# Attention pass: the matmuls that spread the per-head shares are split into two groups with separate PSUM banks and semaphores, and the copy of the carry shares into SBUF moves into the following trip

A Trainium2 kernel in raw Bass, reviewed for correctness before it was run.

## The reference

~~~python
import numpy as np
import jax
import jax.numpy as jnp
def _softmax(x, axis=-1):
    return jax.nn.softmax(x, axis=axis)
def _gelu(x):
    return jax.nn.gelu(x, approximate=True)
def _silu(x):
    return jax.nn.silu(x)
def _sigmoid(x):
    return jax.nn.sigmoid(x)
def _layernorm(x, axis=-1, eps=1e-05):
    m = jnp.mean(x, axis=axis, keepdims=True)
    v = jnp.var(x, axis=axis, keepdims=True)
    return (x - m) / jnp.sqrt(v + eps)
def _scatter_add(tgt, idx, src, axis=0):
    return tgt.at[idx].add(src)
def _segment_sum(src, seg, n):
    return jax.ops.segment_sum(src, seg, n)
kernel_name = 'mk_gnn_ffn_d2_gnn_r16_b7a4e7'
def setup_inputs(seed: int=0):
    np.random.seed(seed)
    _w = jnp.asarray
    def _rec_inputs():
        import jax
        import jax.numpy as jnp
        _gk = jax.random.key(seed)
        x = -0.0003713 + 1 * jax.random.normal(jax.random.fold_in(_gk, 1), (6250, 256), jnp.float32)
        src = jax.random.randint(jax.random.fold_in(_gk, 2), (100000,), 0, 6250, jnp.int32)
        dst = jax.random.randint(jax.random.fold_in(_gk, 3), (100000,), 0, 6250, jnp.int32)
        _o = jnp.argsort(dst, stable=True)
        src = src[_o]
        dst = dst[_o]
        edge_attr_64 = -9.77346e-05 + 0.999888 * jax.random.normal(jax.random.fold_in(_gk, 12), (100000, 64), jnp.float32)
        return (x, src, dst, edge_attr_64)
    x, src, dst, edge_attr_64 = _rec_inputs()
    def _L0_gnn_setup():
        import jax, jax.numpy as jnp
        import numpy as np
        N_NODES = 3125
        N_EDGES = 50000
        IN_DIM = 256
        E_DIM = 64
        N_HEADS = 8
        OUT_DIM = 32
        NEG_SLOPE = 0.2
        key = jax.random.key(seed)
        ks = jax.random.split(key, 10)
        return {'feat': jax.random.normal(ks[0], (N_NODES, IN_DIM), dtype=jnp.float32), 'edge_attr': jax.random.normal(ks[1], (N_EDGES, E_DIM), dtype=jnp.float32), 'src': jax.random.randint(ks[2], (N_EDGES,), 0, N_NODES, dtype=jnp.int32), 'dst': jax.random.randint(ks[3], (N_EDGES,), 0, N_NODES, dtype=jnp.int32), 'W_fc': jax.random.normal(ks[4], (IN_DIM, N_HEADS * OUT_DIM), dtype=jnp.float32) * (1.0 / np.sqrt(IN_DIM)), 'W_e': jax.random.normal(ks[5], (E_DIM, N_HEADS * OUT_DIM), dtype=jnp.float32) * (1.0 / np.sqrt(E_DIM)), 'attn_h': jax.random.normal(ks[6], (N_HEADS, OUT_DIM), dtype=jnp.float32) * 0.1, 'attn_e': jax.random.normal(ks[7], (N_HEADS, OUT_DIM), dtype=jnp.float32) * 0.1, 'attn_t': jax.random.normal(ks[8], (N_HEADS, OUT_DIM), dtype=jnp.float32) * 0.1, 'bias': jnp.zeros((N_HEADS, OUT_DIM), dtype=jnp.float32)}
    _L0_gnn_all = _L0_gnn_setup()
    _L0_gnn_in = {k: v for k, v in _L0_gnn_all.items() if k in ('W_fc', 'W_e', 'attn_h', 'attn_e', 'attn_t', 'bias')}
    del _L0_gnn_all
    def _L0_ffn_setup():
        import jax, jax.numpy as jnp
        import numpy as np
        B, A = (256, 8)
        IN, OUT = (256, 256)
        SH1, SH2 = (256, 128)
        EH1, EH2 = (128, 64)
        E, TOPK = (4, 2)
        def _shared_mlp(x, W1, b1, W2, b2, W3, b3):
            h = jax.nn.relu(x @ W1 + b1)
            h = jax.nn.relu(h @ W2 + b2)
            return h @ W3 + b3
        def _experts_mlp(x, eW1, eb1, eW2, eb2, eW3, eb3):
            h = jax.nn.relu(jnp.einsum('baf,efh->ebah', x, eW1) + eb1[:, None, None, :])
            h = jax.nn.relu(jnp.einsum('ebah,ehg->ebag', h, eW2) + eb2[:, None, None, :])
            o = jnp.einsum('ebag,ego->ebao', h, eW3) + eb3[:, None, None, :]
            return jnp.moveaxis(o, 0, -1)
        key = jax.random.key(seed)
        ks = jax.random.split(key, 16)
        s = 0.05
        return {'x': jax.random.normal(ks[0], (B, A, IN), jnp.float32), 'sW1': jax.random.normal(ks[1], (IN, SH1), jnp.float32) * s, 'sb1': jnp.zeros((SH1,), jnp.float32), 'sW2': jax.random.normal(ks[2], (SH1, SH2), jnp.float32) * s, 'sb2': jnp.zeros((SH2,), jnp.float32), 'sW3': jax.random.normal(ks[3], (SH2, OUT), jnp.float32) * s, 'sb3': jnp.zeros((OUT,), jnp.float32), 'eW1': jax.random.normal(ks[4], (E, IN, EH1), jnp.float32) * s, 'eb1': jnp.zeros((E, EH1), jnp.float32), 'eW2': jax.random.normal(ks[5], (E, EH1, EH2), jnp.float32) * s, 'eb2': jnp.zeros((E, EH2), jnp.float32), 'eW3': jax.random.normal(ks[6], (E, EH2, OUT), jnp.float32) * s, 'eb3': jnp.zeros((E, OUT), jnp.float32), 'gW': jax.random.normal(ks[7], (IN, E), jnp.float32) * s, 'gb': jnp.zeros((E,), jnp.float32)}
    _L0_ffn_all = _L0_ffn_setup()
    _L0_ffn_in = {k: v for k, v in _L0_ffn_all.items() if k in ('sW1', 'sb1', 'sW2', 'sb2', 'sW3', 'sb3', 'eW1', 'eb1', 'eW2', 'eb2', 'eW3', 'eb3', 'gW', 'gb')}
    del _L0_ffn_all
    def _L1_gnn_setup():
        import jax, jax.numpy as jnp
        import numpy as np
        N_NODES = 4096
        N_EDGES = 65536
        HEADS = 4
        HEAD_DIM = 64
        DIM = 256
        BN_EPS = 1e-05
        key = jax.random.key(seed)
        k1, k2, k3, k4 = jax.random.split(key, 4)
        features = jax.random.normal(k1, (N_NODES, DIM), dtype=jnp.float32)
        src = jax.random.randint(k2, (N_EDGES,), 0, N_NODES, dtype=jnp.int64)
        dst = jax.random.randint(k3, (N_EDGES,), 0, N_NODES, dtype=jnp.int64)
        W_src = jax.random.normal(k4, (DIM, HEADS * HEAD_DIM), dtype=jnp.float32) * (1.0 / np.sqrt(DIM))
        gamma = jnp.ones((DIM,), dtype=jnp.float32)
        beta = jnp.zeros((DIM,), dtype=jnp.float32)
        return {'features': features, 'src': src, 'dst': dst, 'W_src': W_src, 'gamma': gamma, 'beta': beta}
    _L1_gnn_all = _L1_gnn_setup()
    _L1_gnn_in = {k: v for k, v in _L1_gnn_all.items() if k in ('W_src', 'gamma', 'beta')}
    del _L1_gnn_all
    def _L1_ffn_setup():
        import jax, jax.numpy as jnp
        import numpy as np
        B, K, D = (512, 16, 256)
        E = 32
        H = int(D * 0.25)
        key = jax.random.key(seed)
        ks = jax.random.split(key, 7)
        d_rs = D ** (-0.5)
        h_rs = H ** (-0.5)
        x = jax.random.normal(ks[0], (B, K, D), dtype=jnp.float32)
        router_w = jax.random.uniform(ks[1], (E, D), jnp.float32, -d_rs, d_rs)
        router_b = jax.random.uniform(ks[2], (E,), jnp.float32, -d_rs, d_rs)
        W1 = jax.random.uniform(ks[3], (E, D, H), jnp.float32, -h_rs, h_rs)
        b1 = jax.random.uniform(ks[4], (E, H), jnp.float32, -h_rs, h_rs)
        W2 = jax.random.uniform(ks[5], (E, H, D), jnp.float32, -d_rs, d_rs)
        b2 = jax.random.uniform(ks[6], (E, D), jnp.float32, -d_rs, d_rs)
        return {'x': x, 'router_w': router_w, 'router_b': router_b, 'W1': W1, 'b1': b1, 'W2': W2, 'b2': b2}
    _L1_ffn_all = _L1_ffn_setup()
    _L1_ffn_in = {k: v for k, v in _L1_ffn_all.items() if k in ('router_w', 'router_b', 'W1', 'b1', 'W2', 'b2')}
    del _L1_ffn_all
    return {'x': x, 'src': src, 'dst': dst, 'edge_attr_64': edge_attr_64, 'L0_gnn_W_fc': _L0_gnn_in['W_fc'], 'L0_gnn_W_e': _L0_gnn_in['W_e'], 'L0_gnn_attn_h': _L0_gnn_in['attn_h'], 'L0_gnn_attn_e': _L0_gnn_in['attn_e'], 'L0_gnn_attn_t': _L0_gnn_in['attn_t'], 'L0_gnn_bias': _L0_gnn_in['bias'], 'L0_ffn_sW1': _L0_ffn_in['sW1'], 'L0_ffn_sb1': _L0_ffn_in['sb1'], 'L0_ffn_sW2': _L0_ffn_in['sW2'], 'L0_ffn_sb2': _L0_ffn_in['sb2'], 'L0_ffn_sW3': _L0_ffn_in['sW3'], 'L0_ffn_sb3': _L0_ffn_in['sb3'], 'L0_ffn_eW1': _L0_ffn_in['eW1'], 'L0_ffn_eb1': _L0_ffn_in['eb1'], 'L0_ffn_eW2': _L0_ffn_in['eW2'], 'L0_ffn_eb2': _L0_ffn_in['eb2'], 'L0_ffn_eW3': _L0_ffn_in['eW3'], 'L0_ffn_eb3': _L0_ffn_in['eb3'], 'L0_ffn_gW': _L0_ffn_in['gW'], 'L0_ffn_gb': _L0_ffn_in['gb'], 'L1_gnn_W_src': _L1_gnn_in['W_src'], 'L1_gnn_gamma': _L1_gnn_in['gamma'], 'L1_gnn_beta': _L1_gnn_in['beta'], 'L1_ffn_router_w': _L1_ffn_in['router_w'], 'L1_ffn_router_b': _L1_ffn_in['router_b'], 'L1_ffn_W1': _L1_ffn_in['W1'], 'L1_ffn_b1': _L1_ffn_in['b1'], 'L1_ffn_W2': _L1_ffn_in['W2'], 'L1_ffn_b2': _L1_ffn_in['b2']}
def reference(x, src, dst, edge_attr_64, L0_gnn_W_fc, L0_gnn_W_e, L0_gnn_attn_h, L0_gnn_attn_e, L0_gnn_attn_t, L0_gnn_bias, L0_ffn_sW1, L0_ffn_sb1, L0_ffn_sW2, L0_ffn_sb2, L0_ffn_sW3, L0_ffn_sb3, L0_ffn_eW1, L0_ffn_eb1, L0_ffn_eW2, L0_ffn_eb2, L0_ffn_eW3, L0_ffn_eb3, L0_ffn_gW, L0_ffn_gb, L1_gnn_W_src, L1_gnn_gamma, L1_gnn_beta, L1_ffn_router_w, L1_ffn_router_b, L1_ffn_W1, L1_ffn_b1, L1_ffn_W2, L1_ffn_b2):
    import jax
    import jax.numpy as jnp
    def _L0_gnn_ref(feat, edge_attr, src, dst, W_fc, W_e, attn_h, attn_e, attn_t, bias):
        import jax, jax.numpy as jnp
        import numpy as np
        N_NODES = 3125
        N_EDGES = 50000
        IN_DIM = 256
        E_DIM = 64
        N_HEADS = 8
        OUT_DIM = 32
        NEG_SLOPE = 0.2
        N = feat.shape[0]
        H, D = attn_h.shape
        ft = (feat @ W_fc).reshape(N, H, D)
        eh = jnp.einsum('nhd,hd->nh', ft, attn_h)
        et = jnp.einsum('nhd,hd->nh', ft, attn_t)
        fe = (edge_attr @ W_e).reshape(-1, H, D)
        ee = jnp.einsum('ehd,hd->eh', fe, attn_e)
        e = jax.nn.leaky_relu(eh[src] + ee + et[dst], negative_slope=NEG_SLOPE)
        e_max = jax.ops.segment_max(e, dst, num_segments=N)
        e_max = jax.lax.stop_gradient(jnp.where(jnp.isfinite(e_max), e_max, 0.0))
        ex = jnp.exp(e - e_max[dst])
        denom = jax.ops.segment_sum(ex, dst, num_segments=N)
        a = ex / denom[dst]
        msg = ft[src] * a[:, :, None]
        rst = jax.ops.segment_sum(msg, dst, num_segments=N)
        rst = rst + bias[None, :, :]
        return rst.reshape(N, H * D)
    def _L0_ffn_ref(x, sW1, sb1, sW2, sb2, sW3, sb3, eW1, eb1, eW2, eb2, eW3, eb3, gW, gb):
        import jax, jax.numpy as jnp
        import numpy as np
        B, A = (256, 8)
        IN, OUT = (256, 256)
        SH1, SH2 = (256, 128)
        EH1, EH2 = (128, 64)
        E, TOPK = (4, 2)
        def _shared_mlp(x, W1, b1, W2, b2, W3, b3):
            h = jax.nn.relu(x @ W1 + b1)
            h = jax.nn.relu(h @ W2 + b2)
            return h @ W3 + b3
        def _experts_mlp(x, eW1, eb1, eW2, eb2, eW3, eb3):
            h = jax.nn.relu(jnp.einsum('baf,efh->ebah', x, eW1) + eb1[:, None, None, :])
            h = jax.nn.relu(jnp.einsum('ebah,ehg->ebag', h, eW2) + eb2[:, None, None, :])
            o = jnp.einsum('ebag,ego->ebao', h, eW3) + eb3[:, None, None, :]
            return jnp.moveaxis(o, 0, -1)
        all_out = _experts_mlp(x, eW1, eb1, eW2, eb2, eW3, eb3)
        shared = _shared_mlp(x, sW1, sb1, sW2, sb2, sW3, sb3)
        gates = jax.nn.softmax(x @ gW + gb, axis=-1)
        topv, topi = jax.lax.top_k(gates, TOPK)
        topw = jax.nn.softmax(topv, axis=-1)
        sel = jnp.take_along_axis(all_out, topi[:, :, None, :], axis=-1)
        gated = jnp.sum(sel * topw[:, :, None, :], axis=-1)
        return shared + gated
    def _L1_gnn_ref(features, src, dst, W_src, gamma, beta):
        import jax, jax.numpy as jnp
        import numpy as np
        N_NODES = 4096
        N_EDGES = 65536
        HEADS = 4
        HEAD_DIM = 64
        DIM = 256
        BN_EPS = 1e-05
        n = features.shape[0]
        feat_src = (features @ W_src).reshape(n, HEADS, HEAD_DIM)
        msgs = feat_src[src]
        sums = jax.ops.segment_sum(msgs, dst, num_segments=n)
        deg = jax.ops.segment_sum(jnp.ones((msgs.shape[0],), dtype=features.dtype), dst, num_segments=n)
        rst = sums / jnp.maximum(deg, 1.0)[:, None, None]
        rst = rst + features.reshape(n, HEADS, HEAD_DIM)
        x = rst.reshape(n, DIM)
        mean = jnp.mean(x, axis=0)
        var = jnp.mean(jnp.square(x - mean), axis=0)
        x = (x - mean) * jax.lax.rsqrt(var + BN_EPS) * gamma + beta
        return jax.nn.relu(x)
    def _L1_ffn_ref(x, router_w, router_b, W1, b1, W2, b2):
        import jax, jax.numpy as jnp
        import numpy as np
        B, K, D = (512, 16, 256)
        E = 32
        H = int(D * 0.25)
        xf = x.reshape(-1, D)
        logits = xf @ router_w.T + router_b
        idx = jnp.argmax(logits, axis=-1)
        w1t = jnp.take(W1, idx, axis=0)
        h = jnp.einsum('nd,ndh->nh', xf, w1t) + jnp.take(b1, idx, axis=0)
        h = jax.nn.relu(h)
        w2t = jnp.take(W2, idx, axis=0)
        out = jnp.einsum('nh,nhd->nd', h, w2t) + jnp.take(b2, idx, axis=0)
        out = jax.nn.relu(out)
        return out.reshape(x.shape)
    x = x + _L0_gnn_ref(_layernorm(x, axis=-1), edge_attr_64, src, dst, L0_gnn_W_fc, L0_gnn_W_e, L0_gnn_attn_h, L0_gnn_attn_e, L0_gnn_attn_t, L0_gnn_bias)
    x = x + _L0_ffn_ref(_layernorm(x, axis=-1)[None], L0_ffn_sW1, L0_ffn_sb1, L0_ffn_sW2, L0_ffn_sb2, L0_ffn_sW3, L0_ffn_sb3, L0_ffn_eW1, L0_ffn_eb1, L0_ffn_eW2, L0_ffn_eb2, L0_ffn_eW3, L0_ffn_eb3, L0_ffn_gW, L0_ffn_gb)[0]
    x = x + _L1_gnn_ref(_layernorm(x, axis=-1), src, dst, L1_gnn_W_src, L1_gnn_gamma, L1_gnn_beta)
    x = x + _L1_ffn_ref(_layernorm(x, axis=-1)[None], L1_ffn_router_w, L1_ffn_router_b, L1_ffn_W1, L1_ffn_b1, L1_ffn_W2, L1_ffn_b2)[0]
    return x
_drawn_inputs = setup_inputs
def setup_inputs(seed=0):
    import zlib
    import numpy as np
    out = dict(_drawn_inputs(seed))
    spreads = {'L0_gnn_bias': (0.0, 0.1),
     'L0_ffn_sb1': (0.0, 0.33),
     'L0_ffn_sb2': (0.0, 0.1),
     'L0_ffn_sb3': (0.0, 0.1),
     'L0_ffn_eb1': (0.0, 0.656),
     'L0_ffn_eb2': (0.0, 0.378),
     'L0_ffn_eb3': (0.0, 0.1),
     'L0_ffn_gb': (0.0, 0.327),
     'L1_gnn_gamma': (1.0, 0.2),
     'L1_gnn_beta': (0.0, 0.1)}
    factors = {'L1_ffn_b1': 8.0, 'L1_ffn_b2': 3.833}
    for name, (base, spread) in spreads.items():
        noise = np.random.default_rng([zlib.crc32(name.encode()), seed]).standard_normal(out[name].shape)
        drawn = base * np.exp(spread * noise) if base else spread * noise
        out[name] = jnp.asarray(drawn.astype(out[name].dtype))
    for name, factor in factors.items():
        out[name] = (out[name] * factor).astype(out[name].dtype)
    return out
~~~

## The kernel before

This version passed the check below.

Parts that the change does not touch are left out, as marked.

~~~python
from contextlib import ExitStack, contextmanager
import concourse.bass as bass
from concourse import mybir
fp32 = mybir.dt.float32
bf16 = mybir.dt.bfloat16
i32 = mybir.dt.int32
u32 = mybir.dt.uint32
ALU = mybir.AluOpType
ACT = mybir.ActivationFunctionType
AX = mybir.AxisListType
P = 125
N, E, D = 6250, 100000, 256
NT = N // P
ES = E // P
KD = D // 128
H0, HD = 8, 32
DE = 64
NG, SH1, SH2, EH1, EH2 = 4, 256, 128, 128, 64
NE, EH = 32, 64
HB = NE * EH // 128
NR = N + P
QB = 100
UT = 16
EPS = 1e-5
SLOPE = 0.2
LOW = -1.0e30
SKIP = 4000000
GT = 2
GC = GT * P
# ... lines 30 to 47 left out
def program(nc, x, src, dst, edge_attr, W_fc, W_e, attn_h, attn_e, attn_t, bias, sW1, sb1, sW2, sb2, sW3, sb3,
            eW1, eb1, eW2, eb2, eW3, eb3, gW, gb, W_src, gamma, beta, router_w, router_b, W1, b1, W2, b2, out):
    ctx = ExitStack()
    def dram(name, shape, dt=fp32):
        return nc.dram_tensor(name, shape, dt, kind="Internal").ap()
    FT = dram("ft_rows", (N, D + H0))
    ETD = dram("et_rows", (N, H0))
    STARTD = dram("et_at_starts", (E, H0))
    PRED = dram("score_parts", (E, H0))
    CONTD = dram("edge_goes_on", (E,))
    RANKD = dram("edge_rank", (E,))
    RSUMD = dram("sums_by_rank", (N, D))
    XND = dram("normed_rows", (N, D))
    with ctx:
        def sb(stack, name, shape, dt=fp32):
            return stack.enter_context(nc.sbuf_tensor(name, shape, dt))
        def ps(stack, name, shape, dt=fp32):
            return stack.enter_context(nc.psum_tensor(name, shape, dt))
        current = []
        def sem(name):
            current[-1][1].append(current[-1][0].enter_context(nc.semaphore(name)))
            return current[-1][1][-1]
        def gather_sem(name):
            return ctx.enter_context(nc.semaphore(name))
# ... lines 72 to 85 left out
        pace = {e: ctx.enter_context(nc.semaphore(f"pace_{e}")) for e in ("pe", "act", "dve", "pool", "sp")}
        MEAN = sb(ctx, "MEAN", [P, NT])
        RSTD = sb(ctx, "RSTD", [P, NT])
        ST = sb(ctx, "ST", [P, NT * 6])
# ... lines 90 to 94 left out
        DEG = sb(ctx, "DEG", [P, NT])
        RDEG = sb(ctx, "RDEG", [P, NT])
        FIRSTI = sb(ctx, "FIRSTI", [P, NT], i32)
        RANKI = sb(ctx, "RANKI", [P, NT], i32)
        SRCT = sb(ctx, "SRCT", [P, ES], i32)
        RELT = sb(ctx, "RELT", [P, ES])
        BASEI = sb(ctx, "BASEI", [1, ES], i32)
        def xt(i):
            return X[:, ds(i * D, D)]
        with phase(), ExitStack() as s:
            X = sb(s, "X0", [P, NT * D])
# ... lines 106 to 110 left out
        with phase(), ExitStack() as s:
            ACC = sb(s, "ACC0", [128, KD * NR])
            attend(nc, sb, ps, sem, sems, pace, FT, PRED, CONTD, ident, iota, SRCT, RELT, BASEI, ACC)
            rank_rows(nc, sb, ps, sem, sems, pace, "a", ident, None, ACC, RSUMD)
        X = sb(ctx, "X", [P, NT * D])
# ... lines 116 to 120 left out
        with phase(), ExitStack() as s:
            norm_stats(nc, sb, sem, "c", X, ST, MEAN, RSTD, epsc)
            store_normed(nc, sb, sem, sems, pace, X, MEAN, RSTD, XND)
            ACC = sb(s, "ACC1", [128, KD * NR])
# ... lines 125 to 151 left out
def norm_stats(nc, sb, sem, tag, X, ST, MEAN, RSTD, epsc, rows=False):
    stats_done, sd_done = sem(f"stats_done_{tag}"), sem(f"sd_done_{tag}")
    with ExitStack() as s:
        MV = sb(s, f"MV{tag}", [P, NT, 2])
        SD = sb(s, f"SD{tag}", [P, NT])
# ... lines 157 to 176 left out
def embed_nodes(nc, sb, ps, sem, sems, pace, x, W_fc, attn_h, attn_t, X, ST, MEAN, RSTD, ident, epsc, FT, ETD):
    x_in, w_in = sem("x_in"), sem("w_in")
    with ExitStack() as s:
        W = sb(s, "Wext", [128, KD, D + 2 * H0])
        AH = sb(s, "AH", [128, D])
        AT = sb(s, "ATb", [128, D])
        TMP = sb(s, "Wtmp", [128, D])
# ... lines 184 to 205 left out
        WX = D + 2 * H0
# ... lines 207 to 272 left out
def prepare_edges(nc, sb, ps, sem, sems, pace, src, dst, edge_attr, W_e, attn_e, ident, iota, below,
                  ETD, STARTD, PRED, CONTD, RANKD, DEG, RDEG, FIRSTI, RANKI, SRCT, RELT, BASEI):
    C = 16
    NCH = ES // C
    with ExitStack() as s:
        V = sb(s, "V", [P, ES * H0])
        F = sb(s, "F", [P, ES * H0])
        DX = sb(s, "DX", [P, ES + 2])
        DXI = sb(s, "DXI", [P, ES + 2], i32)
        ZB = sb(s, "ZB", [128, 128], bf16)
        with ExitStack() as t:
            QI = sb(t, "QI", [QB, ES // QB, P], i32)
            QF = sb(t, "QF", [QB, ES // QB, P])
# ... lines 286 to 289 left out
            DA = sb(t, "DA", [P, ES])
            DB = sb(t, "DB", [P, ES])
            WE = sb(t, "WE", [128, D])
            AE = sb(t, "AE", [128, D])
            VB = sb(t, "VB", [128, 2 * H0])
            pQ = ps(t, "pQ", [128, 512])
            pE = [ps(t, f"pE{k}", [128, 512]) for k in range(2)]
            pX = [ps(t, f"pX{k}", [128, 512]) for k in range(2)]
# ... lines 298 to 301 left out
            with nc.Block() as block:
# ... lines 303 to 316 left out
                def _(dve):
# ... lines 318 to 340 left out
                    for b in range(ES // QB):
                        dve.wait_ge(qt, b + 1)
                        nc.vector.tensor_copy(SRCT[:, b * QB:(b + 1) * QB], pQ[0:P, 0:QB]).then_inc(qc, 1)
                @block.tensor
                def _(pe):
                    pe.wait_ge(prep, 2)
                    for b in range(ES // QB):
                        if b:
                            pe.wait_ge(qc, b)
                        nc.tensor.transpose(pQ[0:P, 0:QB], QF[:, b, :], ident[0:QB, 0:QB]).then_inc(qt, 1)
            e_in, e_free = sems("attr_in", 2), sems("attr_free", 2)
            tr, cp = sems("attr_T", 2), sems("attr_Tcopied", 2)
# ... lines 353 to 415 left out
            INC = sb(t, "INC", [P, 2, NT])
            NEQ = sb(t, "NEQ", [P, NT])
            UN = sb(t, "UN", [P, NT])
            TOT = sb(t, "TOT", [P, 2])
            with nc.Block() as block:
                @block.vector
                def _(dve):
# ... lines 423 to 439 left out
                    for n, to in enumerate((FIRSTI, RANKI)):
                        nc.vector.scalar_tensor_tensor(to[:, :], INC[:, n, :], pQ[0:P, n:n + 1], UN[:, :], ALU.add, ALU.add)
                @block.tensor
                def _(pe):
                    pe.wait_ge(tot, 1)
                    for n in range(2):
                        last = nc.tensor.matmul(pQ[0:P, n:n + 1], below[0:P, 0:P], TOT[:, n:n + 1], start=True, stop=True)
                    last.then_inc(pre, 1)
        st_et = sem.gather("et_loaded")[0]
        with ExitStack() as t:
            ETS = sb(t, "ETS", [P, NT * H0])
            K = 10
# ... lines 452 to 472 left out
        with ExitStack() as t:
            CONT = sb(t, "CONT", [P, ES])
            RK = sb(t, "RK", [P, ES])
            ONE = sb(t, "ONE", [P, ES])
            C0 = sb(t, "C0", [P, H0])
            OFF = sb(t, "OFF", [P, 1])
            TOTR = sb(t, "TOTR", [P, 1])
            RQ = sb(t, "RQ", [QB, ES // QB, P])
            OFFQ = sb(t, "OFFQ", [QB, ES // QB])
            BASEF = sb(t, "BASEF", [1, ES])
# ... lines 483 to 547 left out
def attend(nc, sb, ps, sem, sems, pace, FT, PRED, CONTD, ident, iota, SRCT, RELT, BASEI, ACC):
    NCH = ES // UT
    SL = 3
    HT = UT // 2
    RW = D + H0
    with ExitStack() as s:
        G = [sb(s, f"G{k}", [P, UT, RW]) for k in range(SL)]
        idx = [sb(s, f"aidx{k}", [P, UT], i32) for k in range(SL)]
        HOT = [sb(s, f"AHOT{k}", [P, UT, P]) for k in range(SL)]
        PRE = [sb(s, f"PRE{k}", [P, UT, H0]) for k in range(SL)]
        CONTU = sb(s, "CONTU", [128, NCH * P + 1])
        LOWC = sb(s, "LOWC", [128, 1])
        SC = sb(s, "SCT", [P, H0, UT])
        CT = sb(s, "CTU", [128, P + 1])
        PEN = sb(s, "PENU", [128, P + 1])
        U = {n: sb(s, f"U_{n}", [128, P]) for n in ("f", "b", "m", "ex", "fs", "bs", "a", "first", "own", "rest")}
        WHOLE = sb(s, "WHOLE", [128, NCH])
        WPEN = sb(s, "WPEN", [128, NCH])
        ATT = sb(s, "ATT", [P, H0, UT])
        HSEL = sb(s, "HSEL", [128, H0])
        MSEL = sb(s, "MSEL", [128, UT])
        HSELT = sb(s, "HSELT", [H0, 128])
        FSEL = sb(s, "FSEL", [H0, KD, 128])
        Q = sb(s, "Qends", [128, 7, UT])
        QS = sb(s, "QS", [H0, 7 * UT])
        MR = sb(s, "MR", [H0, UT + 1])
        TR = sb(s, "TR", [H0, UT + 1])
        XA = sb(s, "XA", [H0, 3, UT])
        R = {n: sb(s, f"R_{n}", [H0, UT]) for n in ("pc", "mn", "d0", "d1", "ta", "tw", "tn", "sb", "sn", "be", "aw", "an")}
        FC = [sb(s, f"FC{h}", [128, KD, HT]) for h in range(2)]
        LC = [sb(s, f"LC{h}", [128, KD, HT]) for h in range(2)]
        VAL = [sb(s, f"VAL{h}", [128, KD, HT]) for h in range(2)]
        FT1 = [sb(s, f"FT1{h}", [128, KD, HT]) for h in range(2)]
        BU = sb(s, "BU", [128, UT])
        BU1 = sb(s, "BU1", [128, 1])
        WP = sb(s, "WP", [H0, UT + 1])
        AL = [sb(s, f"AL{k}", [128, 2, KD, UT]) for k in range(SL)]
        pU = ps(s, "pU", [128, 512])
        pQ = ps(s, "apQ", [128, 512])
        pV = ps(s, "apV", [128, 512])
        NBK = 4
        pA = [ps(s, f"apA{m}", [128, 512]) for m in range(NBK)]
        MQ, SQ, FQ, GQ, CQ, PQ, WQ = range(7)
        ld, sel, sel2 = sem("parts_in"), sem("sel_set"), sem("sel_T")
        with nc.Block() as block:
            @block.sync
            def _(sp):
                cv = CONTD.rearrange("(c m j) -> m c j", m=UT, j=P)
                for h in range(H0):
                    sp.dma_start(CONTU[h * UT:(h + 1) * UT, 0:NCH * P].rearrange("m (c j) -> m c j", j=P), cv).then_inc(ld, 16)
                sp.wait_ge(ld, 16 * H0)
            @block.gpsimd
            def _(pool):
                for one in (HSEL, HSELT):
                    nc.gpsimd.memset(one[:, :], 1.0).then_inc(sel, 1)
                nc.gpsimd.memset(FSEL[:, :, :], 1.0).then_inc(sel, 1)
                pool.wait_ge(sel, 3)
                n = 3
                for one, pat, base, mul in ((HSEL, [[-UT, H0]], 0, 1), (HSEL, [[UT, H0]], UT - 1, -1),
                                            (HSELT, [[1, 128]], 0, -UT), (HSELT, [[-1, 128]], UT - 1, UT)):
                    nc.gpsimd.affine_select(out=one[:, :], in_=one[:, :], compare_op=ALU.is_ge, fill=0.0,
                                            base=base, pattern=pat, channel_multiplier=mul).then_inc(sel, 1)
                    n += 1
                    pool.wait_ge(sel, n)
                for sign, base in ((1, 0), (-1, HD - 1)):
                    nc.gpsimd.affine_select(out=FSEL[:, :, :], in_=FSEL[:, :, :], compare_op=ALU.is_ge, fill=0.0, base=base,
                                            pattern=[[128 * sign, KD], [sign, 128]], channel_multiplier=-HD * sign).then_inc(sel, 1)
                    n += 1
                    pool.wait_ge(sel, n)
                nc.gpsimd.iota(BU[:, :], pattern=[[-1, UT]], base=0, channel_multiplier=1,
                               allow_small_or_imprecise_dtypes=True).then_inc(sel2, 1)
            @block.vector
            def _(dve):
                nc.vector.memset(CONTU[:, NCH * P:NCH * P + 1], 0.0)
                nc.vector.memset(ACC[:, :], 0.0)
                nc.vector.memset(MSEL[:, :], 0.0)
                nc.vector.memset(LOWC[:, :], LOW)
                nc.vector.memset(WP[:, :], 0.0)
                for one in (FC[1], LC[1], VAL[0]):
                    nc.vector.memset(one[:, :, :], 0.0)
                nc.vector.memset(AL[SL - 1][:, :, :, :], 0.0)
                nc.vector.memset(MR[:, :], LOW)
                nc.vector.memset(TR[:, :], 1.0)
                dve.wait_ge(sel2, 1)
                dve.drain()
                for h in range(H0):
                    nc.vector.scalar_tensor_tensor(MSEL[:, :], BU[:, :], float(h * UT), MSEL[:, :], ALU.is_equal, ALU.add)
                    dve.drain()
                dve.wait_ge(ld, 16 * H0)
                nc.vector.tensor_reduce(WHOLE[:, :], CONTU[:, 0:NCH * P].rearrange("p (c j) -> p c j", j=P), AX.X, ALU.min)
                dve.drain()
                nc.vector.tensor_scalar(WPEN[:, :], WHOLE[:, :], 1.0, -LOW, ALU.subtract, ALU.mult)
        g_in, pre_in = sem.gather("arows", SL), sems("pre_in", SL)
        g_free, idx_ready, pre_free = sem("arows_free"), sem("aidx_ready"), sem("pre_free")
        e_ready, u_ready, v_ready, x_ready = sem("scores_T"), sem("scores_U"), sem("scores_less_max"), sem("scores_exp")
        pen_ready, q_ready, qs_ready = sem("pen_ready"), sem("ends_ready"), sem("ends_by_head")
        xa_ready, xe_ready, s_ready, su_ready = sem("chain_args"), sem("chain_exp"), sem("shares_ready"), sem("shares_U")
        a_ready, at_ready, att_ready = sem("attn_U"), sem("attn_T"), sem("attn_ready")
        hot, hot_free, w_ready = sem("ahot"), sem("ahot_free"), sem("aweighted")
        fc_ready, val_ready = sems("firsts_ready", 2), sems("firsts_done", 2)
        prod, pfree = sems("aprod", NBK), sems("abank_free", NBK)
        CPB = UT // NBK
        WB = 4
        WG = UT // WB
        def slots_of(k, i):
            return (k + 1) % SL, i + (k + 1) // SL
        with nc.Block() as block:
            @block.gpsimd
            def _(pool):
                def gather(c, k, i, more=True):
                    hold(pool, g_free, c * WG + 1, pace["pool"])
                    nc.gpsimd.tensor_copy(idx[k][:, :], SRCT[:, ds(c * UT, UT)]).then_inc(idx_ready, 1)
                    hold(pool, idx_ready, c + 1, pace["pool"])
                    for m in range(UT):
                        if m and m % WB == 0:
                            hold(pool, g_free, c * WG + m // WB + 1, pace["pool"])
                        pool.indirect_dma_start(G[k][:, m, :], None, FT[:, :],
                                                bass.IndirectOffsetOnAxis(ap=idx[k][:, m:m + 1], axis=0)
                                                ).then_inc(g_in[k], 16)
                rotate(pool, NCH, SL, lambda c, k, i: None, gather)
            @block.sync
            def _(sp):
                pv = PRED.rearrange("(t p) h -> p t h", p=P)
                def load(c, k, i, more=True):
                    hold(sp, pre_free, c + 1, pace["sp"])
                    sp.dma_start(PRE[k][:, :, :], pv[:, ds(c * UT, UT), :]).then_inc(pre_in[k], 16)
# ... lines 674 to 676 left out
            def _(act):
# ... lines 678 to 686 left out
                def chain(c):
                    hold(act, xa_ready, c + 1, pace["act"])
                    nc.scalar.activation(XA[:, :, :], XA[:, :, :], ACT.Exp).then_inc(xe_ready, 1)
                def attention(c):
                    hold(act, at_ready, c + 1, pace["act"])
                    nc.scalar.activation(ATT[:, :, :], pV[0:P, 0:128].rearrange("p (h m) -> p h m", m=UT),
                                         ACT.Copy).then_inc(att_ready, 1)
                def first(c, k, i):
                    act.sem_inc(fc_ready[1], 1)
                    for step in (penalties, exponentials, chain, attention):
                        step(c)
                def finish(h, n):
                    hold(act, val_ready[h], n, pace["act"])
# ... lines 700 to 702 left out
                def rest(c, k, i, more):
# ... lines 704 to 714 left out
                            act.drain()
                            nc.scalar.activation(LC[h][:, :, j:j + 1], acc[:, :, ds(r, 1)], ACT.Copy)
                            nc.scalar.activation(FC[h][:, :, j:j + 1], sums[:, :, 0:1], ACT.Copy)
                            nc.scalar.activation(acc[:, :, ds(r + 1, P - 1)], sums[:, :, 1:P], ACT.Copy).then_inc(pfree[b], 1)
                        hold(act, pfree[NBK - 1], c * CPB + (h + 1) * (CPB // 2) + 1, pace["act"])
                        act.sem_inc(fc_ready[h], 1)
                        if h == 0:
                            finish(1, c + 1)
                        else:
                            finish(0, c + 1)
                    if more:
                        attention(c + 1)
                act.load(regs[1], BASEI[0:1, 0:HT])
                rotate(act, NCH, SL, first, rest)
                finish(1, NCH + 1)
            @block.tensor
            def _(pe):
                pe.sem_inc(g_free, SL * WG)
                pe.sem_inc(hot_free, SL)
                for b in range(NBK):
                    pe.sem_inc(pfree[b], 1)
                def scores(c):
                    hold(pe, e_ready, c + 1, pace["pe"])
                    nc.tensor.transpose(pU[:, 0:P], SC[:, :, :].rearrange("p h m -> p (h m)"),
                                        ident[0:P, 0:P]).then_inc(u_ready, 1)
                def ends(c):
                    hold(pe, q_ready, c + 1, pace["pe"])
                    nc.tensor.matmul(pQ[0:H0, 0:7 * UT], HSEL[:, :], Q[:, :, :].rearrange("p q m -> p (q m)"),
                                     start=True, stop=True).then_inc(qs_ready, 1)
                def shares(c):
                    hold(pe, s_ready, c + 1, pace["pe"])
                    nc.tensor.matmul(pQ[:, 128:128 + UT], HSELT[:, :], R["be"][:, :], start=True, stop=True)
                    for n, v in enumerate((R["aw"], R["an"])):
                        for f in range(KD):
                            o = 160 + (n * KD + f) * UT
                            last = nc.tensor.matmul(pQ[:, o:o + UT], FSEL[:, f, :], v[:, :], start=True, stop=True)
                    last.then_inc(su_ready, 1)
                def attention(c):
                    hold(pe, a_ready, c + 1, pace["pe"])
                    nc.tensor.transpose(pV[0:P, 0:128], U["a"][:, :], ident[:, :]).then_inc(at_ready, 1)
                def first(c, k, i):
                    for step in (scores, ends, shares, attention):
                        step(c)
                def rest(c, k, i, more):
                    steps = {0: scores, 5: ends}
                    hold(pe, hot, c * 2 + 2, pace["pe"])
                    for m in range(UT):
                        if more and m in steps:
                            steps[m](c + 1)
                        b = m % NBK
                        if m % WB == 0:
                            hold(pe, w_ready, c * WG + m // WB + 1, pace["pe"])
                        hold(pe, pfree[b], c * CPB + m // NBK + 1, pace["pe"])
                        for f in range(KD):
                            last = nc.tensor.matmul(pA[b][:, f * P:(f + 1) * P], G[k][:, m, f * 128:(f + 1) * 128],
                                                    HOT[k][:, m, :], start=True, stop=True)
                        last.then_inc(prod[b], 1)
                        if m % WB == WB - 1:
                            hold(pe, prod[b], c * CPB + m // NBK + 1, pace["pe"])
                            pe.sem_inc(g_free, 1)
                    pe.sem_inc(hot_free, 1)
                    if more:
                        shares(c + 1)
                        attention(c + 1)
                rotate(pe, NCH, SL, first, rest)
            @block.vector
            def _(dve):
                def scores(c, k, i):
                    hold(dve, g_in[k], i * (16 * UT) + 16 * UT, pace["dve"])
                    hold(dve, pre_in[k], i * 16 + 16, pace["dve"])
                    nc.vector.tensor_tensor(SC[:, :, :].rearrange("p h m -> p m h"), G[k][:, :, D:RW], PRE[k][:, :, :], ALU.add)
                    dve.drain()
                    dve.sem_inc(pre_free, 1)
                    nc.vector.scalar_tensor_tensor(SC[:, :, :], SC[:, :, :], SLOPE, SC[:, :, :], ALU.mult,
                                                   ALU.max).then_inc(e_ready, 1)
                def onehots(c, k, h):
                    if h == 0:
                        dve.wait_ge(hot_free, c + 1)
                    nc.vector.tensor_tensor(HOT[k][:, h * HT:(h + 1) * HT, :],
                                            iota[0:P, 0:P].unsqueeze(1).to_broadcast([P, HT, P]),
                                            RELT[:, ds(c * UT + h * HT, HT)].unsqueeze(2).to_broadcast([P, HT, P]),
                                            ALU.is_equal).then_inc(hot, 1)
                def maxima(c):
                    hold(dve, u_ready, c + 1, pace["dve"])
                    dve.wait_ge(pen_ready, c + 1)
                    nc.vector.tensor_tensor_scan(U["f"][:, :], PEN[:, 0:P], pU[:, 0:P], LOW, ALU.add, ALU.max)
                    nc.vector.tensor_tensor_scan(U["b"][:, ::-1], PEN[:, 1:P + 1][:, ::-1], pU[:, 0:P][:, ::-1], LOW,
                                                 ALU.add, ALU.max)
                    dve.drain()
                    nc.vector.tensor_tensor(U["m"][:, :], U["f"][:, :], U["b"][:, :], ALU.max)
                    dve.drain()
                    nc.vector.tensor_tensor(U["m"][:, :], pU[:, 0:P], U["m"][:, :], ALU.subtract).then_inc(v_ready, 1)
                    nc.vector.tensor_tensor_scan(U["first"][:, :], CT[:, 0:P], CT[:, 0:P], 1.0, ALU.mult, ALU.min)
                def sums(c):
# ... lines 809 to 824 left out
                def joint_maxima(c):
                    dve.wait_ge(qs_ready, c + 1)
                    nc.vector.tensor_copy(QS[:, :], pQ[0:H0, 0:7 * UT])
                    dve.drain()
                    nc.vector.tensor_tensor_scan(MR[:, 1:UT + 1], ends_of(PQ), ends_of(MQ), MR[:, 0:1], ALU.add, ALU.max)
# ... lines 830 to 835 left out
                    nc.vector.tensor_copy(MR[:, 0:1], MR[:, UT:UT + 1])
                    dve.drain()
                    nc.vector.tensor_tensor(XA[:, 0, :], R["pc"][:, :], R["mn"][:, :], ALU.subtract)
                    nc.vector.tensor_tensor(XA[:, 1, :], ends_of(FQ), R["mn"][:, :], ALU.subtract)
                    dve.drain()
                    nc.vector.tensor_tensor(XA[:, 2, :], XA[:, 1, :], WP[:, 1:UT + 1], ALU.mult).then_inc(xa_ready, 1)
                    nc.vector.tensor_tensor(U["own"][:, :], U["a"][:, :], U["first"][:, :], ALU.mult)
                def joint_shares(c):
                    dve.wait_ge(xe_ready, c + 1)
                    nc.vector.tensor_tensor(R["d0"][:, :], XA[:, 0, :], WP[:, 1:UT + 1], ALU.mult)
                    nc.vector.tensor_tensor(R["d1"][:, :], ends_of(SQ), XA[:, 2, :], ALU.mult)
                    nc.vector.tensor_tensor(R["sb"][:, :], ends_of(GQ), XA[:, 1, :], ALU.mult)
                    dve.drain()
                    nc.vector.tensor_tensor_scan(TR[:, 1:UT + 1], R["d0"][:, :], R["d1"][:, :], TR[:, 0:1], ALU.mult, ALU.add)
                    dve.drain()
                    nc.vector.tensor_tensor(R["ta"][:, :], TR[:, 0:UT], XA[:, 0, :], ALU.mult)
                    dve.drain()
                    nc.vector.tensor_tensor(R["sn"][:, :], R["ta"][:, :], R["sb"][:, :], ALU.add)
                    nc.vector.tensor_tensor(R["tw"][:, :], R["ta"][:, :], WP[:, 0:UT], ALU.mult)
                    nc.vector.tensor_copy(TR[:, 0:1], TR[:, UT:UT + 1])
                    dve.drain()
                    nc.vector.reciprocal(R["sn"][:, :], R["sn"][:, :])
                    nc.vector.tensor_tensor(R["tn"][:, :], R["ta"][:, :], R["tw"][:, :], ALU.subtract)
                    nc.vector.tensor_copy(WP[:, 0:1], WP[:, UT:UT + 1])
                    dve.drain()
                    nc.vector.tensor_tensor(R["be"][:, :], R["sb"][:, :], R["sn"][:, :], ALU.mult)
                    nc.vector.tensor_tensor(R["aw"][:, :], R["tw"][:, :], R["sn"][:, :], ALU.mult)
                    nc.vector.tensor_tensor(R["an"][:, :], R["tn"][:, :], R["sn"][:, :], ALU.mult).then_inc(s_ready, 1)
                    nc.vector.tensor_tensor(U["rest"][:, :], U["a"][:, :], U["own"][:, :], ALU.subtract)
                def attention(c, k):
                    dve.wait_ge(su_ready, c + 1)
                    nc.vector.tensor_tensor(BU[:, :], pQ[:, 128:128 + UT], MSEL[:, :], ALU.mult)
                    dve.drain()
                    nc.vector.tensor_reduce(BU1[:, :], BU[:, :], AX.X, ALU.add)
                    dve.drain()
                    nc.vector.scalar_tensor_tensor(U["a"][:, :], U["own"][:, :], BU1[:, 0:1], U["rest"][:, :],
                                                   ALU.mult, ALU.add).then_inc(a_ready, 1)
                    nc.vector.tensor_copy(AL[k][:, :, :, :],
                                          pQ[:, 160:160 + 2 * KD * UT].rearrange("p (n f m) -> p n f m", f=KD, m=UT))
                def weight(c, k, n):
                    if n == 0:
                        dve.wait_ge(att_ready, c + 1)
                    m = n * WB
                    v = G[k][:, m:m + WB, 0:D].rearrange("p m (h d) -> p m h d", d=HD)
                    nc.vector.tensor_tensor(v, v, ATT[:, :, m:m + WB].rearrange("p h m -> p m h").unsqueeze(3)
                                            .to_broadcast([P, WB, H0, HD]), ALU.mult).then_inc(w_ready, 1)
                def firsts(n, k, h):
                    a = slice(h * HT, (h + 1) * HT)
                    dve.wait_ge(fc_ready[h], n)
                    nc.vector.tensor_tensor(FT1[h][:, :, :], LC[h][:, :, :], AL[k][:, 1, :, a], ALU.mult)
                    dve.drain()
                    nc.vector.tensor_tensor(FT1[h][:, :, :], FT1[h][:, :, :], FC[h][:, :, :], ALU.add)
                    dve.drain()
                    for f in range(KD):
                        last = nc.vector.tensor_tensor_scan(VAL[h][:, f, :], AL[k][:, 0, f, a], FT1[h][:, f, :],
                                                            VAL[1 - h][:, f, HT - 1:HT], ALU.mult, ALU.add)
                    last.then_inc(val_ready[h], 1)
                def first(c, k, i):
                    scores(c, k, i)
                    maxima(c)
                    onehots(c, k, 0)
                    sums(c)
                    joint_maxima(c)
                    onehots(c, k, 1)
                    joint_shares(c)
                    attention(c, k)
                def rest(c, k, i, more):
                    n, (kn, rn) = c + 1, slots_of(k, i)
                    if more:
                        scores(n, kn, rn)
                    weight(c, k, 0)
                    if more:
                        maxima(n)
                    weight(c, k, 1)
                    if more:
                        onehots(n, kn, 0)
                    firsts(c + 1, (k - 1) % SL, 1)
                    if more:
                        sums(n)
                    weight(c, k, 2)
                    if more:
                        joint_maxima(n)
                    weight(c, k, 3)
                    firsts(c + 1, k, 0)
                    if more:
                        joint_shares(n)
                        onehots(n, kn, 1)
                        attention(n, kn)
                rotate(dve, NCH, SL, first, rest)
                firsts(NCH + 1, (NCH - 1) % SL, 1)
def sum_segments(nc, sb, ps, sem, sems, pace, tag, TABLE, iota, SRCT, RELT, BASEI, ACC):
    K = 8
    with ExitStack() as s:
        G = [[sb(s, f"G{tag}{k}_{m}", [P, D]) for m in range(K)] for k in range(2)]
        HOT = [sb(s, f"HOT{tag}{k}", [P, K, P]) for k in range(2)]
        OFF = [sb(s, f"OFF{tag}{k}", [P, K, P]) for k in range(2)]
        NREL = [sb(s, f"NREL{tag}{k}", [P, K]) for k in range(2)]
        idx = [sb(s, f"idx{tag}{k}", [P, K], i32) for k in range(2)]
        pA = [ps(s, f"pA{tag}{m}", [128, 512]) for m in range(K)]
        g_in = [sem.gather(f"rows_in_{tag}{k}", K) for k in range(2)]
        idx_ready = sems(f"idx_ready_{tag}", 2)
        hot, prod = sems(f"onehot_{tag}", 2), sems(f"prod_{tag}", K)
        pfree = sems(f"sum_bank_free_{tag}", K)
        with nc.Block() as block:
            @block.gpsimd
            def _(pool):
                with pool.Fori(0, ES // (2 * K)) as g:
                    for k in range(2):
                        hold(pool, prod[K - 1], g * 2 + k + 1, pace["pool"])
                        nc.gpsimd.tensor_copy(idx[k][:, :], SRCT[:, ds((g * 2 + k) * K, K)]).then_inc(idx_ready[k], 1)
                        hold(pool, idx_ready[k], g + 1, pace["pool"])
                        for m in range(K):
                            pool.indirect_dma_start(G[k][m][:, :], None, TABLE[:, :],
                                                    bass.IndirectOffsetOnAxis(ap=idx[k][:, m:m + 1], axis=0)
                                                    ).then_inc(g_in[k][m], 16)
            @block.tensor
            def _(pe):
# ... lines 953 to 994 left out
def rank_rows(nc, sb, ps, sem, sems, pace, tag, ident, weight, ACC, RSUMD):
    K = 5
    with ExitStack() as s:
# ... lines 998 to 1000 left out
        W = sb(s, f"RWT{tag}", [128, KD, D])
# ... lines 1002 to 1052 left out
def add_attention(nc, sb, sem, sems, pace, x, RSUMD, RANKI, bias, X, ST):
    K = 5
    b_in = sem("bias_in")
    with ExitStack() as s:
        Y = [sb(s, f"Y{k}", [P, K * D]) for k in range(2)]
        idx = [sb(s, f"yidx{k}", [P, K], i32) for k in range(2)]
        BI = sb(s, "BI", [P, D])
# ... lines 1060 to 1098 left out
def store_normed(nc, sb, sem, sems, pace, X, MEAN, RSTD, XND):
    K = 5
# ... lines 1101 to 1124 left out
def gated_experts(nc, sb, ps, sem, sems, pace, sW1, sb1, sW2, sb2, sW3, sb3, eW1, eb1, eW2, eb2, eW3, eb3, gW, gb,
                  X, ST, MEAN, RSTD, ident, ones):
    NB = NG * EH2 // 128
    with ExitStack() as s:
# ... lines 1129 to 1137 left out
        GW = sb(s, "GW", [128, KD, NG])
        GB = sb(s, "GB", [1, NG])
# ... lines 1140 to 1143 left out
        SEL = sb(s, "SEL", [NG, NB, 128])
# ... lines 1145 to 1166 left out
        NM = KD + 1 + NG + NB
# ... lines 1168 to 1205 left out
        NGR = NT // GT
# ... lines 1207 to 1390 left out
def mean_layer(nc, sb, ps, sem, sems, pace, RSUMD, RANKI, RDEG, gamma, beta, W1, W2, M1, M2, X, ST, MEAN,
               RSTD, ident, epsc):
    K = 5
    with ExitStack() as s:
        GA = sb(s, "GA", [128, KD])
        BE = sb(s, "BE", [128, KD])
        Z = sb(s, "Z", [128, KD, N])
        BST = sb(s, "BST", [128, KD, NT, 6])
        BMV = sb(s, "BMV", [128, KD, 2])
        SC = sb(s, "SC", [128, KD])
        SH = sb(s, "SH", [128, KD])
        Y = [sb(s, f"mY{k}", [P, K * D]) for k in range(2)]
# ... lines 1403 to 1532 left out
def top_experts(nc, sb, ps, sem, sems, pace, router_w, router_b, M1, b1, M2, b2, X, MEAN, RSTD, ident, iota, ones, out):
    with ExitStack() as s:
        RWN = sb(s, "RWN", [NE, D])
        RW = sb(s, "RW", [128, KD, NE])
        RB = sb(s, "RB", [1, NE])
        MB1 = sb(s, "MB1", [128, HB])
        MB2 = sb(s, "MB2", [NE, D])
        OFFM = sb(s, "OFFM", [NE, NE, EH], bf16)
        xn = [sb(s, f"txn{k}", [P, D]) for k in range(GT)]
        xT = [sb(s, f"txT{k}", [128, KD, GC]) for k in range(2)]
        LG = sb(s, "LG", [P, GT, NE])
        T8 = sb(s, "T8", [P, GT, 8])
        I8 = sb(s, "I8", [P, GT, 8], u32)
        IF = sb(s, "IF", [P, GT])
        OH = sb(s, "OH", [P, GT, NE])
        OT = [sb(s, f"OT{k}", [NE, GC]) for k in range(2)]
        OTB = [sb(s, f"OTB{k}", [NE, GC], bf16) for k in range(2)]
        hid = sb(s, "hid", [128, HB, GC])
        O = [sb(s, f"O{k}", [P, D]) for k in range(GT)]
        pT = ps(s, "tpT", [128, 512])
        pL = ps(s, "tpL", [128, 512])
        pH = [ps(s, f"tpH{k}", [128, 512]) for k in range(4)]
        NGR = NT // GT
# ... lines 1556 to 1587 left out
        with nc.Block() as block:
            @block.vector
            def _(dve):
                def route(g, k):
# ... lines 1592 to 1595 left out
                    hold(dve, l_ready, g + 1, pace["dve"])
                    nc.vector.tensor_copy(LG[:, :, :], pL[0:P, 0:GT * NE].rearrange("p (k e) -> p k e", e=NE))
                    dve.drain()
                    for m in range(GT):
# ... lines 1600 to 1608 left out
                    hold(dve, ot_ready, g + 1, pace["dve"])
                    nc.vector.tensor_copy(OTB[k][:, :], pL[0:NE, 256:256 + GC])
                    nc.vector.tensor_copy(OT[k][:, :], pL[0:NE, 256:256 + GC]).then_inc(ot_copied, 1)
                def rest(g, k, more):
                    if more:
# ... lines 1614 to 1636 left out
            def _(pe):
# ... lines 1638 to 1648 left out
                def logits(g, k):
                    hold(pe, x_ready, g + 1, pace["pe"])
                    for m in range(GT):
                        o = pL[0:P, m * NE:(m + 1) * NE]
                        for c in range(KD):
                            nc.tensor.matmul(o, xT[k][:, c, m * P:(m + 1) * P], RW[:, c, :], start=(c == 0), stop=False)
                        last = nc.tensor.matmul(o, ones[:, 0:P], RB[:, :], start=False, stop=True)
                    last.then_inc(l_ready, 1)
                def choice(g):
                    hold(pe, oh_ready, g + 1, pace["pe"])
                    for m in range(GT):
                        last = nc.tensor.transpose(pL[0:NE, 256 + m * P:256 + (m + 1) * P], OH[:, m, :], ident[0:P, 0:P])
                    last.then_inc(ot_ready, 1)
                def first(g, k):
# ... lines 1663 to 1706 left out
_INS = ["x", "src", "dst", "edge_attr_64", "L0_gnn_W_fc", "L0_gnn_W_e", "L0_gnn_attn_h", "L0_gnn_attn_e", "L0_gnn_attn_t",
# ... lines 1708 to 1711 left out
def kernel(**inputs):
# ... lines 1713 to 1718 left out
    for name in _INS:
        a = _np.ascontiguousarray(inputs[name])
        arrays[f"in_{name}_dram"] = a
        args.append(nc.dram_tensor(f"in_{name}_dram", a.shape, _mybir.dt.from_np(a.dtype), kind="ExternalInput").ap())
    args.append(nc.dram_tensor("out_0_dram", (N, D), _mybir.dt.from_np(_np.dtype("float32")), kind="ExternalOutput").ap())
# ... lines 1724 to 1727 left out
~~~

## The change

The attention pass needs two things from the per-head shares: a factor for each run's own edges, which gates the attention transpose, and the carry coefficients `AL`, which only `firsts` needs later. The change signals the first matmul alone through `bu_ready`, so VectorE can finish `U["a"]` and TensorE can transpose it sooner. The four carry matmuls then run after the transpose into a new bank `pL`, and VectorE copies them to `AL[k]` in the middle of `rest`, just before the first of its `firsts` calls.

~~~diff
--- before.py
+++ after.py
@@ -584,8 +584,9 @@
         AL = [sb(s, f"AL{k}", [128, 2, KD, UT]) for k in range(SL)]
         pU = ps(s, "pU", [128, 512])
         pQ = ps(s, "apQ", [128, 512])
         pV = ps(s, "apV", [128, 512])
+        pL = ps(s, "apL", [128, 512])
         NBK = 4
         pA = [ps(s, f"apA{m}", [128, 512]) for m in range(NBK)]
         MQ, SQ, FQ, GQ, CQ, PQ, WQ = range(7)
         ld, sel, sel2 = sem("parts_in"), sem("sel_set"), sem("sel_T")
@@ -640,9 +641,10 @@
         g_in, pre_in = sem.gather("arows", SL), sems("pre_in", SL)
         g_free, idx_ready, pre_free = sem("arows_free"), sem("aidx_ready"), sem("pre_free")
         e_ready, u_ready, v_ready, x_ready = sem("scores_T"), sem("scores_U"), sem("scores_less_max"), sem("scores_exp")
         pen_ready, q_ready, qs_ready = sem("pen_ready"), sem("ends_ready"), sem("ends_by_head")
-        xa_ready, xe_ready, s_ready, su_ready = sem("chain_args"), sem("chain_exp"), sem("shares_ready"), sem("shares_U")
+        xa_ready, xe_ready, s_ready, su_ready = sem("chain_args"), sem("chain_exp"), sem("shares_ready"), sem("shares_before")
+        bu_ready = sem("own_shares")
         a_ready, at_ready, att_ready = sem("attn_U"), sem("attn_T"), sem("attn_ready")
         hot, hot_free, w_ready = sem("ahot"), sem("ahot_free"), sem("aweighted")
         fc_ready, val_ready = sems("firsts_ready", 2), sems("firsts_done", 2)
         prod, pfree = sems("aprod", NBK), sems("abank_free", NBK)
@@ -740,21 +742,22 @@
                 def ends(c):
                     hold(pe, q_ready, c + 1, pace["pe"])
                     nc.tensor.matmul(pQ[0:H0, 0:7 * UT], HSEL[:, :], Q[:, :, :].rearrange("p q m -> p (q m)"),
                                      start=True, stop=True).then_inc(qs_ready, 1)
-                def shares(c):
+                def own_shares(c):
                     hold(pe, s_ready, c + 1, pace["pe"])
-                    nc.tensor.matmul(pQ[:, 128:128 + UT], HSELT[:, :], R["be"][:, :], start=True, stop=True)
+                    nc.tensor.matmul(pQ[:, 128:128 + UT], HSELT[:, :], R["be"][:, :], start=True, stop=True).then_inc(bu_ready, 1)
+                def shares_before(c):
                     for n, v in enumerate((R["aw"], R["an"])):
                         for f in range(KD):
-                            o = 160 + (n * KD + f) * UT
-                            last = nc.tensor.matmul(pQ[:, o:o + UT], FSEL[:, f, :], v[:, :], start=True, stop=True)
+                            o = (n * KD + f) * UT
+                            last = nc.tensor.matmul(pL[:, o:o + UT], FSEL[:, f, :], v[:, :], start=True, stop=True)
                     last.then_inc(su_ready, 1)
                 def attention(c):
                     hold(pe, a_ready, c + 1, pace["pe"])
                     nc.tensor.transpose(pV[0:P, 0:128], U["a"][:, :], ident[:, :]).then_inc(at_ready, 1)
                 def first(c, k, i):
-                    for step in (scores, ends, shares, attention):
+                    for step in (scores, ends, own_shares, attention, shares_before):
                         step(c)
                 def rest(c, k, i, more):
                     steps = {0: scores, 5: ends}
                     hold(pe, hot, c * 2 + 2, pace["pe"])
@@ -773,10 +776,11 @@
                             hold(pe, prod[b], c * CPB + m // NBK + 1, pace["pe"])
                             pe.sem_inc(g_free, 1)
                     pe.sem_inc(hot_free, 1)
                     if more:
-                        shares(c + 1)
+                        own_shares(c + 1)
                         attention(c + 1)
+                        shares_before(c + 1)
                 rotate(pe, NCH, SL, first, rest)
             @block.vector
             def _(dve):
                 def scores(c, k, i):
@@ -861,25 +865,27 @@
                     nc.vector.tensor_tensor(R["be"][:, :], R["sb"][:, :], R["sn"][:, :], ALU.mult)
                     nc.vector.tensor_tensor(R["aw"][:, :], R["tw"][:, :], R["sn"][:, :], ALU.mult)
                     nc.vector.tensor_tensor(R["an"][:, :], R["tn"][:, :], R["sn"][:, :], ALU.mult).then_inc(s_ready, 1)
                     nc.vector.tensor_tensor(U["rest"][:, :], U["a"][:, :], U["own"][:, :], ALU.subtract)
-                def attention(c, k):
-                    dve.wait_ge(su_ready, c + 1)
+                def attention(c):
+                    dve.wait_ge(bu_ready, c + 1)
                     nc.vector.tensor_tensor(BU[:, :], pQ[:, 128:128 + UT], MSEL[:, :], ALU.mult)
                     dve.drain()
                     nc.vector.tensor_reduce(BU1[:, :], BU[:, :], AX.X, ALU.add)
                     dve.drain()
                     nc.vector.scalar_tensor_tensor(U["a"][:, :], U["own"][:, :], BU1[:, 0:1], U["rest"][:, :],
                                                    ALU.mult, ALU.add).then_inc(a_ready, 1)
-                    nc.vector.tensor_copy(AL[k][:, :, :, :],
-                                          pQ[:, 160:160 + 2 * KD * UT].rearrange("p (n f m) -> p n f m", f=KD, m=UT))
                 def weight(c, k, n):
                     if n == 0:
                         dve.wait_ge(att_ready, c + 1)
                     m = n * WB
                     v = G[k][:, m:m + WB, 0:D].rearrange("p m (h d) -> p m h d", d=HD)
                     nc.vector.tensor_tensor(v, v, ATT[:, :, m:m + WB].rearrange("p h m -> p m h").unsqueeze(3)
                                             .to_broadcast([P, WB, H0, HD]), ALU.mult).then_inc(w_ready, 1)
+                def shares_before(c, k):
+                    hold(dve, su_ready, c + 1, pace["dve"])
+                    nc.vector.tensor_copy(AL[k][:, :, :, :],
+                                          pL[:, 0:2 * KD * UT].rearrange("p (n f m) -> p n f m", f=KD, m=UT))
                 def firsts(n, k, h):
                     a = slice(h * HT, (h + 1) * HT)
                     dve.wait_ge(fc_ready[h], n)
                     nc.vector.tensor_tensor(FT1[h][:, :, :], LC[h][:, :, :], AL[k][:, 1, :, a], ALU.mult)
@@ -897,9 +903,9 @@
                     sums(c)
                     joint_maxima(c)
                     onehots(c, k, 1)
                     joint_shares(c)
-                    attention(c, k)
+                    attention(c)
                 def rest(c, k, i, more):
                     n, (kn, rn) = c + 1, slots_of(k, i)
                     if more:
                         scores(n, kn, rn)
@@ -908,8 +914,9 @@
                         maxima(n)
                     weight(c, k, 1)
                     if more:
                         onehots(n, kn, 0)
+                    shares_before(c, k)
                     firsts(c + 1, (k - 1) % SL, 1)
                     if more:
                         sums(n)
                     weight(c, k, 2)
@@ -919,9 +926,9 @@
                     firsts(c + 1, k, 0)
                     if more:
                         joint_shares(n)
                         onehots(n, kn, 1)
-                        attention(n, kn)
+                        attention(n)
                 rotate(dve, NCH, SL, first, rest)
                 firsts(NCH + 1, (NCH - 1) % SL, 1)
 def sum_segments(nc, sb, ps, sem, sems, pace, tag, TABLE, iota, SRCT, RELT, BASEI, ACC):
     K = 8
~~~

## The check

The check is the build for the chip, then a run in the instruction-level simulator with its race detector on. The run must end, and the outputs must be finite and agree with the reference within bounds. The ways it can end:

A. it passes
B. a data race: two accesses to the same memory (SBUF, PSUM or DRAM) that nothing orders, a PSUM bank conflict among them
C. a semaphore race: a wait that different increments can meet, or an increment or clear that is not ordered with a wait and can change what the wait sees
D. deadlock or hang: instructions wait on each other for ever, whether the build finds the cycle, the simulator stops, or the run times out
E. NaN or inf turns up in an output or on the way
F. wrong values: finite, but they differ from the reference by more than the check allows
G. a read of memory that was never written or still holds another tile's data, or an access out of bounds
H. the build refuses the kernel: no space, an operand or instruction that the hardware rules do not allow, or a check of the builder such as low-precision accumulation
I. the chip stops the program with an error

## The review, before the run

**PSUM space.** `pU`, `pQ`, `pV`, `pL` and four `pA` make eight one-bank tensors, which is exactly all of PSUM. `sum_segments` also allocates eight banks (`pA` with `K = 8`) under the same outer context, so no outer bank is held. It fits.

**pL, write to read.** TensorE writes columns 0 to 63, with `o = (n * KD + f) * UT` giving 0, 16, 32 and 48. VectorE reads `pL[:, 0:2 * KD * UT]`, which is 0:64 in the same (n f m) order. Every byte read has been written. Each matmul has start and stop set on its own columns, so nothing accumulates. The read waits on `su_ready`, raised by the last of the four.

**pL, read to next write.** TensorE's `shares_before(c+1)` follows `attention(c+1)`, which holds `a_ready` at c+2. VectorE raises that in `attention(n)` at the end of `rest(c)`, after the `AL` copy, with drains between. Ordered.

**pQ.** `own_shares` writes 128:144 and `ends` writes 0:112 of the same bank.
- After `bu_ready`, TensorE does not touch `pQ` until `ends(c+1)`. That needs `q_ready` from `sums(n)`, which VectorE issues after it has read `pQ` for `BU`.
- The `QS` copy precedes `s_ready`, which `own_shares` holds. No bank conflict.

**R["aw"], R["an"].** This is the place that deserves the least trust, because TensorE now reads them after `a_ready`, when VectorE has already moved on.
- The next writer is `joint_shares(n)` in `rest(c)`. It sits after `shares_before(c, k)`, which waits for `su_ready >= c + 1`, so the matmuls have finished.
- The `rest` code before that point (`scores`, `maxima`, `weight`, `onehots`) writes none of these tiles.
- `shares_before` on TensorE has no hold of its own, but `own_shares` already held `s_ready` on that engine for the same chunk.

**U["a"].** The transpose reads it, and `joint_maxima(n)` is expected to overwrite it. `weight(c, k, 0)` waits for `att_ready`, which follows `at_ready`, so the transpose is done.

**AL slots.** `rest(c)` writes `AL[k]`.
- `firsts(c + 1, (k - 1) % SL, 1)` reads the previous slot, filled one trip earlier. At c = 0 that is slot 2, zeroed by the memset of `AL[SL - 1]`.
- `firsts(c + 1, k, 0)` reads the new slot after the drains inside the previous `firsts`. This holds on the last trip too, when `sums` and `joint_maxima` are skipped.
- Slot k is overwritten three trips later, and its last reader runs one trip after the fill. With `SL = 3` this is safe.
- The closing `firsts(NCH + 1, (NCH - 1) % SL, 1)` reads slot 1, filled in trip 49.

**Counts.** `NCH` is 50. TensorE raises `bu_ready` and `su_ready` once in `first` and once in each of 49 trips with `more`, so 50 each. VectorE waits for `bu_ready` up to 50 in `attention`. It waits for `su_ready` up to 50 because `shares_before(c, k)` is outside `if more`. Each semaphore has a single producer.

**Deadlock.** TensorE issues `shares_before(c)` before it enters `rest(c)`, and that needs only `a_ready` at c+1, given at the end of `rest(c-1)` or in `first`. VectorE's new wait therefore depends on nothing that it does later. `weight(c, k, 2)` and `weight(c, k, 3)` stand behind this wait, but TensorE has already passed it. The `hot` wait at `2c + 2` is met before `attention(c)`.

**Numerics and build.** The arithmetic is the same, with a different bank and time for the copy. SBUF use is unchanged, one semaphore is added, and the `attention(c)` signature is updated at both call sites.

**Residual doubt.** `hold`, `rotate` and parts of the ScalarE code are not shown. The new `hold` on VectorE has the same form as the one in `maxima`.

Chances: A 93%, B 2%, C 1%, D 1%, E 0.5%, F 1%, G 0.5%, H 1%, I 0%.

Forecast: A

## The result

The version passed the check.

## Why

The change moves two things later: the four carry matmuls on TensorE and the copy into `AL[k]` on VectorE. It holds because each moved access still has a wait in front of it.

**pL, write to read.** TensorE writes columns 0 to 63, and the last matmul does `last.then_inc(su_ready, 1)`. VectorE reads `pL[:, 0:2 * KD * UT]` only after `hold(dve, su_ready, c + 1, pace["dve"])`. Waiting on `bu_ready` there would have been a slip: it fires after the first matmul alone and would leave the read of `pL` without this order.

**pL, read to next write.** TensorE runs `attention(c + 1)` before `shares_before(c + 1)`, so it holds `a_ready` at c+2 first. VectorE raises that in `attention(n)` at the end of `rest(c)`. The copy is earlier in that same body, with explicit drains between.

**pQ.** After `bu_ready`, VectorE reads `pQ[:, 128:128 + UT]`. TensorE's next instructions are the transpose, which waits for the result of that read, and the carry matmuls, which go to `pL`. Had the carry matmuls stayed in `pQ` and been issued straight after `own_shares`, nothing would have kept TensorE from writing the bank while VectorE read it (not run). The Trainium skill's page "PSUM — Partial Sum Buffer" makes that a collision even at different columns.

**R["aw"] and R["an"].** TensorE now reads them after VectorE has left `attention`. The next writer is `joint_shares(n)`, which stands after `shares_before(c, k)` in `rest`, hence after `su_ready >= c + 1`. There is a second order: `maxima(n)` holds `u_ready`, raised by TensorE's `scores(c + 1)`, which is issued after the carry matmuls of chunk c. Whether the race detector would accept that path alone is not run.

**AL on VectorE.** The copy comes before `firsts(c + 1, k, 0)`, its first reader, and the drains inside `firsts(c + 1, (k - 1) % SL, 1)` separate the two. Placing the copy after `firsts(c + 1, k, 0)` would have read slots 0 and 1 on the first two trips before anything wrote them, and three-chunk-old coefficients from the fourth trip on (not run).

**Last trip.** The call `shares_before(c, k)` is outside `if more`. With `NCH` = 800 / 16 = 50, `bu_ready` and `su_ready` each rise 50 times: once in `first` and 49 times in `rest`. VectorE waits for `su_ready` in all 50 trips. Inside `if more`, chunk 49 would never fill its slot, and `firsts(50, 1, 0)` would use the coefficients of chunk 46 (not run).

**No cycle.** On TensorE, `shares_before(c)` precedes `rest(c)`. On VectorE, the matching wait is inside `rest(c)`, after `weight(c, k, 1)`. VectorE's `attention(c)` has already waited for `bu_ready` from `own_shares(c)`; from there the one printed wait on TensorE before the carry matmuls is `a_ready` at c+1, and VectorE gave that before it entered `rest(c)`.

**Space.** Three banks, `pL` and four `pA` make eight, which is all of PSUM.

**Not settled.** The body of `sums`, parts of the ScalarE code, `hold` and `rotate` are left out, so the place where `q_ready` is raised, and the mapping of chunks to slots, rest on the names, the call sites and the pass. The `BU` read of `pQ` is ordered before `ends(c + 1)` by printed lines, since TensorE's `attention(c)` holds `a_ready` first. No timing is shown, so the intended gain is unproven.

## On a chip

The pass shows order and values in the simulator. It leaves open the real overlap of TensorE and VectorE on PSUM, where the PSUM page says a collision raises an error and can return wrong data; the semaphore order read from the code argues against one. No chip run and no timing is shown.

## The review in hindsight

The forecast was right. The deciding step was on `R["aw"]` and `R["an"]`: the review asked who writes them next after TensorE's read had moved later, and found that "It sits after `shares_before(c, k)`, which waits for `su_ready >= c + 1`". The count on the last trip was the other step that mattered, since the copy runs outside `if more` while the next chunk's work does not.

One step was stated more firmly than the printed lines allow. "That needs `q_ready` from `sums(n)`" names the place that raises `q_ready`, but that line is left out; the pass is consistent with it and does not prove it. The conclusion stands without that line, because TensorE's `attention(c)` holds `a_ready`, which VectorE raises after the `BU` read, before `ends(c + 1)` is issued.

The review also did not mention the second order on `R["aw"]` through `u_ready`, which makes that place less fragile than it was ranked.

## What to carry to other kernels

When a matmul is moved later on its engine, list its SBUF operands and find their next writer on every other engine; the old wait may have covered the read only because it came earlier. When a copy moves from one trip's end into the next trip's body, check that it runs on the last trip, that it still comes before its first reader, and that the slot count still covers the time from the fill to the last reader. Before splitting one semaphore into two, check for each reader which of the two its data needs, and keep the later writes out of a PSUM bank that another engine reads meanwhile.
